# A change to a kernel

A Trainium2 kernel in raw Bass. Each change is traced through the code before it is run; then its result is given, and at the end why.

## The inputs

From the reference program:

~~~python
kernel_name = 'mk_hybrid_d1_jaxref_r8_4a864f'
~~~

The reference program's inputs, by name, type and shape:

~~~text
L0_attn_a_x: float32 [16, 256, 128]
L0_attn_a_attn_circuit_params: float32 [16, 8]
L0_attn_a_ffn_circuit_params: float32 [16]
L0_attn_a_w1: float32 [512, 16]
L0_attn_a_b1: float32 [512]
L0_attn_a_w2: float32 [128, 512]
L0_attn_a_b2: float32 [128]
L0_attn_a_gamma1: float32 [128]
L0_attn_a_beta1: float32 [128]
L0_attn_a_gamma2: float32 [128]
L0_attn_a_beta2: float32 [128]
L0_attn_b_Wq: float32 [128, 128]
L0_attn_b_Wk: float32 [128, 128]
L0_attn_b_Wv: float32 [128, 128]
L0_attn_b_Wo: float32 [128, 128]
L0_attn_b_bo: float32 [128]
L0_attn_b_w: float32 [16]
L0_attn_b_v: float32 [16]
L0_ffn_W1: float32 [8, 128, 512]
L0_ffn_W2: float32 [8, 512, 128]
L0_ffn_Wg: float32 [128, 8]
L0_ffn_bg: float32 [8]
~~~

## The kernel

This version passes the check below. Parts that the changes do not touch are left out, as marked.

~~~python
from contextlib import ExitStack
import concourse.bass as bass
import concourse.mybir as mybir
import numpy as np
FP32 = mybir.dt.float32
BF16 = mybir.dt.bfloat16
I32 = mybir.dt.int32
U32 = mybir.dt.uint32
ALU = mybir.AluOpType
ACT = mybir.ActivationFunctionType
AX = mybir.AxisListType
P = 128
BATCH, SEQ, C = 16, 256, 128
TOK = BATCH * SEQ
NT = TOK // P
NE, HID = 8, 512
NHC = HID // P
SLOT_TILES = NT + NE
EPS = 1e-5
ROUND = 1.5 * 2.0 ** 23
NQ, FFN = 16, 512
NFC = FFN // P
NH, HD = 16, 8
CT = 4
NCH = NT // CT
SLOTS_EMPTY = 2 * 16
INV_2PI = 1.0 / (2.0 * np.pi)
TWO_PI = float(np.float32(2.0 * np.pi))
TWO_PI_HI = 6.28125
TWO_PI_LO = 2.0 * np.pi - TWO_PI_HI
class Steps:
    def __init__(self, eng, sem, run, per_run):
        self.eng, self.sem, self.base, self.per_run, self.n = eng, sem, run * per_run, per_run, 0
    def __call__(self, ins):
        self.n += 1
        ins.then_inc(self.sem, 1)
        self.eng.wait_ge(self.sem, self.base + self.n)
    def end(self):
        assert self.n == self.per_run
def block_a(nc, x, y, t1, t2, xb, w, const, x_here):
    N = CT * C
    with ExitStack() as stack:
        def sb(name, shape, dt=FP32):
            return stack.enter_context(nc.sbuf_tensor("a_" + name, shape, dt))
        def bank(name, shape):
            return stack.enter_context(nc.psum_tensor("a_" + name, shape, FP32))
        def sem(name):
            return stack.enter_context(nc.semaphore("a_" + name))
        NORMS = ("in", "mid", "out", "moe")
        stats = {n: sb("stats_" + n, [P, CT, 6]) for n in NORMS}
        mv = {n: sb("mv_" + n, [P, CT, 2]) for n in NORMS}
        vare = {n: sb("vare_" + n, [P, CT]) for n in NORMS}
        rstd = {n: sb("rstd_" + n, [P, CT]) for n in NORMS}
        minus_mean = {n: sb("minus_mean_" + n, [P, CT]) for n in NORMS}
        offset = {n: sb("offset_" + n, [P, CT]) for n in NORMS}
        ang = sb("ang", [P, CT * NQ])
        turns = sb("turns", [P, CT * NQ])
        qT = sb("qT", [NQ, CT * P])
        hT = sb("hT", [P, NFC, CT * P])
        xnT = sb("xnT", [P, CT * P])
        qT_bank = bank("qT_bank", [P, CT * P])
        h_bank = [bank(f"h_bank{b}", [P, CT * P]) for b in range(2)]
        ffn_bank = [bank(f"ffn_bank{b}", [P, CT * C]) for b in range(2)]
        xnT_bank = bank("xnT_bank", [P, CT * P])
        moments = {n: sem("moments_" + n) for n in NORMS}
        scales = {n: sem("scales_" + n) for n in NORMS}
        steps = {n: sem("steps_" + n) for n in ("in", "y", "mid", "x1", "q", "z2", "x", "act_y", "act_q")}
        y_ready = sem("y_ready")
        angle_y = sem("angle_y")
        cos_y = sem("cos_y")
        x1_ready = sem("x1_ready")
        angle_q = sem("angle_q")
        cos_q = sem("cos_q")
        x1b_ready = sem("x1b_ready")
        xb_ready = sem("xb_ready")
        q_ready = sem("q_ready")
        qT_psum = sem("qT_psum")
        qT_sbuf = sem("qT_sbuf")
        h_psum = sem("h_psum")
        h_sbuf = sem("h_sbuf")
        ffn_psum = sem("ffn_psum")
        normed_mid, normed_out, scaled_out = sem("normed_mid"), sem("normed_out"), sem("scaled_out")
        xn_ready = sem("xn_ready")
        xnT_psum = sem("xnT_psum")
        xnT_sbuf = sem("xnT_sbuf")
        logits_psum = sem("logits_psum")
        block = stack.enter_context(nc.Block())
        def part(a, c, k=None, cols=None):
            if k is None:
                return a[:, c * N:(c + 1) * N]
            return a[:, c * N + k * C:c * N + (k + 1) * C]
        def in_steps(stages):
            for s in range(NCH + max(lag for _, lag in stages)):
                for f, lag in stages:
                    if 0 <= s - lag < NCH:
                        f(s - lag)
        def tiles(a, c):
            return part(a, c).rearrange("p (t n) -> p t n", t=CT)
        def each_tile(name):
            return const[name][:, :].unsqueeze(1).broadcast_to((P, CT, C))
        @block.vector
        def _(dve):
            def stats_of(n, src, c, step):
                for k in range(CT):
                    last = nc.vector.bn_stats(stats[n][:, k, :], part(src, c, k))
                step(last)
                for k in range(CT):
                    last = nc.vector.bn_aggr(mv[n][:, k, :], stats[n][:, k, :])
                step(last)
                nc.vector.tensor_scalar(minus_mean[n][:, :], mv[n][:, :, 0], -1.0, None, ALU.mult)
                nc.vector.tensor_scalar(vare[n][:, :], mv[n][:, :, 1], EPS, None, ALU.add).then_inc(moments[n], 1)
            def norm_in(c):
                step = Steps(dve, steps["in"], c, 2)
                dve.wait_ge(x_here[c], 16)
                stats_of("in", x, c, step)
                step.end()
            def products_of_y(c):
                step = Steps(dve, steps["mid"], c, HD - 1 + 3)
                dve.wait_ge(cos_y, c + 1)
                heads = part(t1, c).rearrange("p (g d) -> p g d", d=HD)
                for d in range(1, HD):
                    step(nc.vector.tensor_tensor(heads[:, :, d], heads[:, :, d], heads[:, :, d - 1], ALU.mult))
                step(nc.vector.tensor_tensor(part(t2, c), part(y, c), part(t1, c), ALU.add))
                stats_of("mid", t2, c, step)
                step.end()
            def x1_of(c):
                step = Steps(dve, steps["x1"], c, 4)
                dve.wait_ge(normed_mid, c + 1)
                step(nc.vector.tensor_tensor(tiles(t1, c), tiles(t1, c), each_tile("gamma1"), ALU.mult))
                nc.vector.tensor_tensor(tiles(y, c), tiles(t1, c), each_tile("beta1"), ALU.add).then_inc(x1_ready, 1)
                dve.wait_ge(x1_ready, c + 1)
                if c >= 1:
                    dve.wait_ge(qT_psum, c)
                q_cols = part(y, c).rearrange("p (t n) -> p t n", t=CT)[:, :, 0:NQ]
                ang3 = ang[:, :].rearrange("p (t n) -> p t n", t=CT)
                turns3 = turns[:, :].rearrange("p (t n) -> p t n", t=CT)
                step(nc.vector.tensor_scalar(ang3, q_cols, INV_2PI, ROUND, ALU.mult, ALU.add))
                step(nc.vector.tensor_scalar(turns[:, :], ang[:, :], ROUND, None, ALU.subtract))
                step(nc.vector.scalar_tensor_tensor(out=ang3, in0=turns3, scalar=-TWO_PI_HI, in1=q_cols,
                                                    op0=ALU.mult, op1=ALU.add))
                nc.vector.scalar_tensor_tensor(out=turns[:, :], in0=turns[:, :], scalar=-TWO_PI_LO, in1=ang[:, :],
                                               op0=ALU.mult, op1=ALU.add).then_inc(angle_q, 1)
                step.end()
            def products_of_q(c):
                step = Steps(dve, steps["q"], c, 3 + NQ // 4 - 2)
                dve.wait_ge(cos_q, c + 1)
                q4 = ang[:, :].rearrange("p (g d) -> p g d", d=4)
                for d in range(1, 4):
                    step(nc.vector.tensor_tensor(q4[:, :, d], q4[:, :, d], q4[:, :, d - 1], ALU.mult))
                qt = ang[:, :].rearrange("p (t n) -> p t n", n=NQ)
                for g in range(1, NQ // 4):
                    last = nc.vector.tensor_tensor(qt[:, :, 4 * g:4 * g + 4], qt[:, :, 4 * g:4 * g + 4],
                                                   qt[:, :, 4 * g - 1:4 * g].broadcast_to((P, CT, 4)), ALU.mult)
                    if g < NQ // 4 - 1:
                        step(last)
                last.then_inc(q_ready, 1)
                step.end()
            def norm_out(c):
                step = Steps(dve, steps["z2"], c, 3)
                dve.wait_ge(ffn_psum, c + 1)
                dve.wait_ge(x1b_ready, c + 1)
                step(nc.vector.tensor_tensor(part(t2, c), ffn_bank[c % 2][:, :], part(t1, c), ALU.add))
                stats_of("out", t2, c, step)
                step.end()
            def x_of(c):
                step = Steps(dve, steps["x"], c, 3)
                dve.wait_ge(scaled_out, c + 1)
                dve.wait_ge(xb_ready, c + 1)
                step(nc.vector.tensor_tensor(part(x, c), part(y, c), part(xb, c), ALU.add))
                stats_of("moe", x, c, step)
                step.end()
            in_steps(((products_of_q, 2), (norm_out, 3), (products_of_y, 1), (norm_in, 0), (x_of, 3), (x1_of, 1)))
        @block.gpsimd
        def _(pool):
            def power(n):
                def stage(c):
                    pool.wait_ge(moments[n], c + 1)
                    nc.gpsimd.tensor_tensor(rstd[n][:, :], vare[n][:, :], const["minus_half"][:, 0:CT],
                                            ALU.pow).then_inc(scales[n], 1)
                    pool.wait_ge(scales[n], 2 * c + 1)
                    nc.gpsimd.tensor_tensor(offset[n][:, :], minus_mean[n][:, :], rstd[n][:, :],
                                            ALU.mult).then_inc(scales[n], 1)
                return stage
            def x_and_beta2(c):
                pool.wait_ge(x_here[c], 16)
                nc.gpsimd.tensor_tensor(tiles(xb, c), tiles(x, c), each_tile("beta2"), ALU.add).then_inc(xb_ready, 1)
            def x1_and_b2(c):
                pool.wait_ge(x1_ready, c + 1)
                nc.gpsimd.tensor_tensor(tiles(t1, c), tiles(y, c), each_tile("b2"), ALU.add).then_inc(x1b_ready, 1)
            def scale_out(c):
                pool.wait_ge(normed_out, c + 1)
                nc.gpsimd.tensor_tensor(tiles(y, c), tiles(y, c), each_tile("gamma2"), ALU.mult).then_inc(scaled_out, 1)
            def angles_of_y(c):
# ... lines 194 to 203 stand in the diff
            def cosines_of_y(c):
                step = Steps(act, steps["act_y"], c, 1)
                act.wait_ge(angle_y, c + 1)
                step(nc.scalar.activation(part(t2, c), part(t1, c), ACT.Abs))
                nc.scalar.activation(part(t1, c), part(t2, c), ACT.Sin, bias=const["half_pi"][:, 0:1],
                                     scale=-1.0).then_inc(cos_y, 1)
            def cosines_of_q(c):
                step = Steps(act, steps["act_q"], c, 1)
                act.wait_ge(angle_q, c + 1)
# ... lines 213 to 225 stand in the diff
            def normed(n, dst, src, ready):
                def stage(c):
                    act.wait_ge(scales[n], 2 * c + 2)
                    for k in range(CT):
                        last = nc.scalar.activation(part(dst, c, k), part(src, c, k), ACT.Identity,
# ... lines 231 to 239 stand in the diff
                pe.wait_ge(q_ready, c + 1)
                for k in range(CT):
                    last = nc.tensor.transpose(qT_bank[0:NQ, k * P:(k + 1) * P], ang[:, k * NQ:(k + 1) * NQ],
                                               const["ident"][:, :])
                last.then_inc(qT_psum, 1)
                pe.wait_ge(qT_sbuf, c + 1)
                for f in range(NFC):
                    if c * NFC + f >= 2:
                        pe.wait_ge(h_sbuf, c * NFC + f - 1)
                    nc.tensor.matmul(h_bank[f % 2][:, :], const["w1T"][:, f * P:(f + 1) * P], qT[:, :],
                                     start=True, stop=True).then_inc(h_psum, 1)
                pe.wait_ge(h_sbuf, (c + 1) * NFC)
                if c >= 2:
                    pe.wait_ge(steps["z2"], 3 * (c - 2) + 1)
                for k in range(CT):
                    for f in range(NFC):
                        last = nc.tensor.matmul(ffn_bank[c % 2][:, k * C:(k + 1) * C], hT[:, f, k * P:(k + 1) * P],
                                                const["w2T"][:, f, :], start=(f == 0), stop=(f == NFC - 1))
                last.then_inc(ffn_psum, 1)
            def turn_xn(c):
                pe.wait_ge(xn_ready, c + 1)
                if c >= 1:
                    pe.wait_ge(xnT_sbuf, c)
                for k in range(CT):
                    last = nc.tensor.transpose(xnT_bank[:, k * P:(k + 1) * P], part(t2, c, k), const["ident"][:, :])
                last.then_inc(xnT_psum, 1)
            def logits(c):
                pe.wait_ge(xnT_sbuf, c + 1)
                for k in range(CT):
# ... lines 269 to 275 stand in the diff
        best = stack.enter_context(nc.sbuf_tensor(tag + "best", [P, NT], FP32))
        isbest = stack.enter_context(nc.sbuf_tensor(tag + "isbest", [P, NT, NE], FP32))
        rankval = stack.enter_context(nc.sbuf_tensor(tag + "rankval", [P, NT, NE], FP32))
        onehot = stack.enter_context(nc.sbuf_tensor(tag + "onehot", [P, NE, NT], BF16))
        tot = stack.enter_context(nc.sbuf_tensor(tag + "tot", [P, NE, NT], FP32))
        cum = stack.enter_context(nc.sbuf_tensor(tag + "cum", [P, NE, NT], FP32))
        cnt = stack.enter_context(nc.sbuf_tensor(tag + "cnt", [P, NE], FP32))
        tiles_a = stack.enter_context(nc.sbuf_tensor(tag + "tiles_a", [P, NE], FP32))
        tiles_e = stack.enter_context(nc.sbuf_tensor(tag + "tiles_e", [P, NE], FP32))
        end_e = stack.enter_context(nc.sbuf_tensor(tag + "end_e", [P, NE], FP32))
        adj = stack.enter_context(nc.sbuf_tensor(tag + "adj", [P, NE], FP32))
        adj2 = stack.enter_context(nc.sbuf_tensor(tag + "adj2", [P, NE], FP32))
        pos = stack.enter_context(nc.sbuf_tensor(tag + "pos", [P, NE, NT], FP32))
        slotf = stack.enter_context(nc.sbuf_tensor(tag + "slotf", [P, NT], FP32))
        past = stack.enter_context(nc.sbuf_tensor(tag + "past", [P, SLOT_TILES, NE], FP32))
        tilef = stack.enter_context(nc.sbuf_tensor(tag + "tilef", [P, SLOT_TILES], FP32))
        pR = stack.enter_context(nc.psum_tensor(tag + "pR", [P, 2, NE * NT], FP32))
        onehot_ready = stack.enter_context(nc.semaphore(tag + "onehot_ready"))
        counts_psum = stack.enter_context(nc.semaphore(tag + "counts_psum"))
        slots_ready = stack.enter_context(nc.semaphore(tag + "slots_ready"))
        scattered = stack.enter_context(nc.semaphore(tag + "scattered"))
        dve_step = stack.enter_context(nc.semaphore(tag + "dve_step"))
        if table is not None:
            dist = stack.enter_context(nc.sbuf_tensor("pt_dist", [P, SEQ], FP32))
            minus_w, ev, top = (stack.enter_context(nc.sbuf_tensor("pt_" + n, [P, NH], FP32))
                                for n in ("minus_w", "ev", "top"))
            grown = stack.enter_context(nc.sbuf_tensor("pt_grown", [P, NH, SEQ], FP32))
            dist_made, dist_ready, grown_made, grown_step, weights, masked = (
                stack.enter_context(nc.semaphore("pt_" + n))
                for n in ("dist_made", "dist_ready", "grown_made", "grown_step", "weights", "masked"))
        block = stack.enter_context(nc.Block())
        @block.vector
        def _(dve):
            done = [0]
            def step(ins):
                done[0] += 1
                ins.then_inc(dve_step, 1)
                dve.wait_ge(dve_step, done[0])
            step(nc.vector.tensor_tensor(logits[:, :, :], const["logits_bank"][:, :].rearrange("p (t e) -> p t e", e=NE),
                                         const["bg"][:, :].unsqueeze(1).broadcast_to((P, NT, NE)), ALU.add))
            step(nc.vector.tensor_reduce(best[:, :], logits[:, :, :], AX.X, ALU.max))
            step(nc.vector.tensor_tensor(isbest[:, :, :], logits[:, :, :],
                                         best[:, :].unsqueeze(2).broadcast_to((P, NT, NE)), ALU.is_equal))
            order = const["order"][:, :].unsqueeze(1).broadcast_to((P, NT, NE))
            step(nc.vector.tensor_tensor(rankval[:, :, :], isbest[:, :, :], order, ALU.mult))
            step(nc.vector.tensor_reduce(best[:, :], rankval[:, :, :], AX.X, ALU.max))
            nc.vector.tensor_tensor(onehot[:, :, :].rearrange("p e t -> p t e"), order,
                                    best[:, :].unsqueeze(2).broadcast_to((P, NT, NE)),
                                    ALU.is_equal).then_inc(onehot_ready, 1)
            if table is not None:
                nc.vector.tensor_scalar(minus_w[:, :], const["w"][:, :], -1.0, None, ALU.mult)
                dve.wait_ge(dist_made, 1)
                nc.vector.tensor_scalar(dist[:, :], dist[:, :], 0.0, None, ALU.max).then_inc(dist_ready, 1)
            dve.wait_ge(counts_psum, 1)
            step(nc.vector.tensor_copy(tot[:, :, :], pR[:, 1, :].rearrange("p (e t) -> p e t", e=NE)))
            flat = "p e t -> p (e t)"
            nc.vector.tensor_tensor_scan(cum[:, :, :].rearrange(flat), tot[:, :, :].rearrange(flat),
                                         const["zero"][:, 0:NE * NT], 0.0, ALU.add, ALU.add)
            step(nc.vector.tensor_reduce(cnt[:, :], tot[:, :, :], AX.X, ALU.add))
            step(nc.vector.tensor_scalar(tiles_a[:, :], cnt[:, :], 1.0 / P, (P - 1) / (2.0 * P), ALU.mult, ALU.add))
            step(nc.vector.tensor_scalar(tiles_e[:, :], tiles_a[:, :], ROUND, ROUND, ALU.add, ALU.subtract))
            step(nc.vector.tensor_tensor_scan(end_e[:, :], tiles_e[:, :], const["zero"][:, 0:NE], 0.0,
                                              ALU.add, ALU.add))
            step(nc.vector.tensor_tensor(adj[:, :], end_e[:, :], tiles_e[:, :], ALU.subtract))
            step(nc.vector.scalar_tensor_tensor(out=adj2[:, :], in0=adj[:, :], scalar=float(P), in1=tot[:, :, 0],
                                                op0=ALU.mult, op1=ALU.add))
            step(nc.vector.tensor_tensor(adj[:, :], adj2[:, :], cum[:, :, 0], ALU.subtract))
            step(nc.vector.tensor_tensor(pos[:, :, :], cum[:, :, :], tot[:, :, :], ALU.subtract))
            step(nc.vector.tensor_tensor(cum[:, :, :], pos[:, :, :], pR[:, 0, :].rearrange("p (e t) -> p e t", e=NE),
                                         ALU.add))
            step(nc.vector.tensor_tensor(pos[:, :, :], cum[:, :, :],
                                         adj[:, :].unsqueeze(2).broadcast_to((P, NE, NT)), ALU.add))
            step(nc.vector.tensor_tensor(cum[:, :, :], pos[:, :, :], onehot[:, :, :], ALU.mult))
            step(nc.vector.tensor_reduce(slotf[:, :], cum[:, :, :].rearrange("p e t -> p t e"), AX.X, ALU.add))
            nc.vector.tensor_copy(const["slot"][:, :], slotf[:, :]).then_inc(slots_ready, 1)
            step(nc.vector.tensor_tensor(past[:, :, :], end_e[:, :].unsqueeze(1).broadcast_to((P, SLOT_TILES, NE)),
                                         const["tileno"][:, :].unsqueeze(2).broadcast_to((P, SLOT_TILES, NE)),
                                         ALU.is_le))
            step(nc.vector.tensor_reduce(tilef[:, :], past[:, :, :], AX.X, ALU.add))
            step(nc.vector.tensor_scalar(const["tile_expert"][:, :], tilef[:, :], float(NE - 1), None, ALU.min))
            if table is not None:
                dve.wait_ge(grown_made, 1 + NH)
                nc.vector.tensor_scalar(top[:, :], ev[:, :], 1.0, float(1.0 / np.sqrt(HD)), ALU.add, ALU.mult)
                nc.vector.tensor_scalar(grown[:, :, :], grown[:, :, :], 1.0, None, ALU.add).then_inc(grown_step, 1)
# ... lines 360 to 363 left out
                nc.vector.tensor_tensor(table[:, :, :], grown[:, :, :],
                                        top[:, :].unsqueeze(2).broadcast_to((P, NH, SEQ)), ALU.mult).then_inc(weights, 1)
        if table is not None:
            @block.scalar
            def _(act):
                nc.scalar.activation(ev[:, :], const["v"][:, :], ACT.Exp).then_inc(grown_made, 1)
                act.wait_ge(dist_ready, 1)
                for h in range(NH):
                    nc.scalar.activation(grown[:, h, :], dist[:, :], ACT.Exp, bias=const["v"][:, h:h + 1],
                                         scale=minus_w[:, h:h + 1]).then_inc(grown_made, 1)
# ... lines 374 to 397 left out
            nc.tensor.matmul(pR[:, 0, :], const["before"][:, :], oh, start=True, stop=True)
            nc.tensor.matmul(pR[:, 1, :], const["ones"][:, :], oh, start=True, stop=True).then_inc(counts_psum, 1)
def expert_tiles(nc, tag, w, const, slots_dram, y_dram):
    U = 4
    assert SLOT_TILES % U == 0
    with ExitStack() as stack:
# ... lines 404 to 425 left out
        def in_steps(eng, stages, begin=None):
            def one(s):
                for f, lag in stages:
                    if 0 <= s - lag < SLOT_TILES:
                        f(s - lag, (s - lag) % U, (s - lag) // U)
            for s in range(FIRST):
                one(s)
            with eng.Fori(0, LOOPED // U) as i:
                if begin is not None:
                    begin(i)
                for k in range(U):
                    for f, lag in stages:
                        j = FIRST + k - lag
                        f(i * U + j, j % U, i + j // U)
            for s in range(FIRST + LOOPED, SLOT_TILES + 3):
                one(s)
# ... lines 442 to 452 left out
        def _(act):
# ... lines 454 to 463 left out
            in_steps(nc.scalar, ((gelu, 1), (copy_y, 3)))
# ... lines 465 to 473 left out
        def _(dve):
# ... lines 475 to 484 left out
            in_steps(nc.vector, ((copy_x, 0), (copy_hidden, 2)))
        @block.tensor
        def _(pe):
# ... lines 488 to 527 left out
            in_steps(nc.tensor, ((turn_x, 0), (up, 1), (turn_hidden, 2), (down, 3)), load_experts)
def combine_and_store(nc, x, y, const, y_dram, gathered, out):
    with ExitStack() as stack:
# ... lines 531 to 542 left out
        def _(dve):
            for c in range(NCH):
                tiles = slice(c * CT, (c + 1) * CT)
                dve.wait_ge(gathered[c], 2 * 16 * CT)
                nc.vector.tensor_tensor(x[:, tiles, :], x[:, tiles, :], y[:, tiles, :], ALU.add).then_inc(added, 1)
# ... lines 548 to 562 left out
def part(a, c, k=None):
    first, n = (c * CT, CT) if k is None else (c * CT + k, 1)
    return a[:, first * C:(first + n) * C]
def layer_norm_stats(nc, stats, mv, vare, src, c, step, moments):
    for k in range(CT):
        last = nc.vector.bn_stats(stats[:, k, :], part(src, c, k))
# ... lines 569 to 572 left out
    nc.vector.tensor_scalar(vare[:, :], mv[:, :, 1], EPS, None, ALU.add).then_inc(moments, 1)
# ... lines 574 to 582 left out
def project(nc, x, y, const, y_dram, gathered, v_ones, q_dram, k_dram, places):
    CHUNK_BATCHES = CT * P // SEQ
    with ExitStack() as stack:
        def sb(name, shape, dt=FP32, n=2):
            return [stack.enter_context(nc.sbuf_tensor(f"p_{name}{p}", shape, dt)) for p in range(n)]
# ... lines 588 to 592 left out
        vare, rstd = sb("vare", [P, CT]), sb("rstd", [P, CT])
# ... lines 594 to 599 left out
        moments, rstd_ready, dve_step = sem("moments"), sem("rstd"), sem("dve_step")
        xn_ready, xnT_psum, xnT_sbuf = sem("xn_ready"), sem("xnT_psum"), sem("xnT_sbuf")
# ... lines 602 to 607 left out
        def _(pool):
# ... lines 609 to 615 left out
            def power(c):
                pool.wait_ge(moments, c + 1)
                nc.gpsimd.tensor_tensor(rstd[c % 2][:, :], vare[c % 2][:, :], const["minus_half"][:, 0:CT],
                                        ALU.pow).then_inc(rstd_ready, 1)
            staged(((gather, 0), (power, 2)))
        @block.vector
        def _(dve):
            def add_and_norm(c):
                step = Steps(dve, dve_step, c, 3)
                dve.wait_ge(gathered[c], 16 * CT)
                step(nc.vector.tensor_tensor(part(x, c), part(x, c),
                                             y[:, c * CT:(c + 1) * CT, :].rearrange("p t c -> p (t c)"), ALU.add))
                layer_norm_stats(nc, stats[c % 2], mv[c % 2], vare[c % 2], x, c, step, moments)
                step.end()
            def xn_of(c):
# ... lines 631 to 633 left out
                for k in range(CT):
                    last = nc.vector.tensor_scalar(fresh[c % 2][:, k * C:(k + 1) * C], part(x, c, k),
                                                   mv[c % 2][:, k, 0:1], rstd[c % 2][:, k:k + 1],
                                                   ALU.subtract, ALU.mult)
                last.then_inc(xn_ready, 1)
            def rest_of(c):
                for n, s in enumerate("qk"):
                    dve.wait_ge(part0_ready, 2 * c + 1 + n)
                    nc.vector.tensor_tensor(rest[s][c % 2][:, :], qk_bank[s][c % 2][:, :], split[s][c % 3][:, 0, :],
                                            ALU.subtract).then_inc(rest_ready, 1)
            def part2_of(c):
                for n, s in enumerate("qk"):
                    dve.wait_ge(part1_ready, 2 * c + 1 + n)
                    nc.vector.tensor_tensor(split[s][c % 3][:, 2, :], rest[s][c % 2][:, :], split[s][c % 3][:, 1, :],
                                            ALU.subtract).then_inc(split_ready, 1)
# ... lines 649 to 655 left out
        def _(act):
# ... lines 657 to 660 left out
            def xn_turned(c):
# ... lines 662 to 671 left out
            staged(((part1_of, 3), (xn_turned, 1), (part0_of, 1)))
# ... lines 673 to 692 left out
        def _(pe):
            def turn(c):
                pe.wait_ge(xn_ready, c + 1)
# ... lines 696 to 715 left out
def attend(nc, const, v_ones, table, q_dram, k_dram, places, ctx_out):
    GAP = 32
    PER = P // GAP
    W = 4
# ... lines 720 to 724 left out
    with ExitStack() as stack:
        def sb(name, shape, dt=FP32):
            return stack.enter_context(nc.sbuf_tensor("t_" + name, shape, dt))
# ... lines 728 to 748 left out
        def in_steps(eng, stages):
            lags = max(lag for _, lag in stages)
            for s in range(NU):
                for f, lag in stages:
                    if s >= lag:
                        f(s - lag, s - lag, 0)
            with eng.Fori(1, BATCH // 2) as i:
                for s in range(NU):
                    for f, lag in stages:
                        f(i * NU + (s - lag), (s - lag) % NU, i if s >= lag else i - 1)
            for s in range(TOTAL, TOTAL + lags):
                for f, lag in stages:
                    if s - lag < TOTAL:
                        f(s - lag, (s - lag) % NU, BATCH // 2 - 1)
# ... lines 763 to 776 left out
        def _(pe):
# ... lines 778 to 838 left out
            in_steps(nc.tensor, ((scores, 0), (turn, 4), (average, 5), (turn_back, 6)))
        @block.vector
        def _(dve):
            def weigh(g, u, pair):
# ... lines 843 to 848 left out
                for k in range(heads):
                    own = slice(k * keys, (k + 1) * keys)
                    last = nc.vector.tensor_tensor_reduce(
                        out=weighted[u % W][:, own], in0=relus[u % 2][:, own], in1=table[:, head + k, SEQ - keys:SEQ],
                        scale=1.0, scalar=0.0, op0=ALU.mult, op1=ALU.max, accum_out=tops[u % W][:, k:k + 1])
                last.then_inc(weighted_done, 1)
            def divide(g, u, pair):
# ... lines 856 to 863 left out
                nc.vector.tensor_tensor(ctx_out[:, bass.ds(done * C, C)].rearrange("p (h d) -> p h d", h=NH),
                                        ctx[:, :, 0:HD], rec[:, :].unsqueeze(2).broadcast_to((P, NH, HD)),
                                        ALU.mult).then_inc(ctx_done, 1)
            nc.vector.memset(ctxT_bank[:, :], 0.0).then_inc(bank_blank, 1)
            in_steps(nc.vector, ((weigh, 0), (divide, 7)))
        @block.gpsimd
        def _(pool):
            def shift(g, u, pair):
# ... lines 872 to 874 left out
                nc.gpsimd.tensor_tensor(view, view, tops[u % W][:, 0:heads].unsqueeze(2).broadcast_to(
                    (P, heads, (tile + 1) * P)), ALU.subtract).then_inc(shifted, 1)
            in_steps(nc.gpsimd, ((shift, 0),))
        @block.scalar
        def _(act):
            def relu(g, u, pair):
# ... lines 881 to 883 left out
                nc.scalar.activation(relus[u % 2][:, :], score_banks[u % 2][:, :], ACT.Relu).then_inc(relu_done, 1)
# ... lines 885 to 899 left out
            in_steps(nc.scalar, ((relu, 0), (exp, 4), (keep_ctxT, 5)))
def attention_out(nc, x, ctx, kept_xn, w, const, logits_bank):
    with ExitStack() as stack:
        def sb(name, shape, dt=FP32):
            return [stack.enter_context(nc.sbuf_tensor(f"o_{name}{p}", shape, dt)) for p in range(2)]
# ... lines 905 to 909 left out
        vare, rstd = sb("vare", [P, CT]), sb("rstd", [P, CT])
        ctxT, xnT = sb("ctxT", [P, CT * P]), sb("xnT", [P, CT * P])
        ctxT_bank, out_bank, xnT_bank = banks("ctxT_bank"), banks("out_bank"), banks("xnT_bank")
        moments, rstd_ready, dve_step, x_plus = sem("moments"), sem("rstd"), sem("dve_step"), sem("x_plus")
        ctxT_psum, ctxT_sbuf, out_psum = sem("ctxT_psum"), sem("ctxT_sbuf"), sem("out_psum")
        xn_ready, xnT_psum, xnT_sbuf, logits_psum = sem("xn_ready"), sem("xnT_psum"), sem("xnT_sbuf"), sem("logits")
        block = stack.enter_context(nc.Block())
        @block.vector
        def _(dve):
            def add_and_norm(c):
# ... lines 920 to 922 left out
                step(nc.vector.tensor_tensor(part(x, c), out_bank[c % 2][:, :], part(x, c), ALU.add))
                layer_norm_stats(nc, stats[c % 2], mv[c % 2], vare[c % 2], x, c, step, moments)
                step.end()
            def xn_of(c):
                dve.wait_ge(rstd_ready, c + 1)
                for k in range(CT):
                    last = nc.vector.tensor_scalar(part(kept_xn, c, k), part(x, c, k), mv[c % 2][:, k, 0:1],
                                                   rstd[c % 2][:, k:k + 1], ALU.subtract, ALU.mult)
                last.then_inc(xn_ready, 1)
            staged(((add_and_norm, 1), (xn_of, 2)))
        @block.gpsimd
        def _(pool):
            def add_bo(c):
                xc = part(x, c).rearrange("p (t n) -> p t n", t=CT)
                nc.gpsimd.tensor_tensor(xc, xc, const["bo"][:, :].unsqueeze(1).broadcast_to((P, CT, C)),
                                        ALU.add).then_inc(x_plus, 1)
            def power(c):
                pool.wait_ge(moments, c + 1)
                nc.gpsimd.tensor_tensor(rstd[c % 2][:, :], vare[c % 2][:, :], const["minus_half"][:, 0:CT],
                                        ALU.pow).then_inc(rstd_ready, 1)
            staged(((add_bo, 0), (power, 1)))
        @block.scalar
        def _(act):
# ... lines 946 to 950 left out
            def xn_turned(c):
# ... lines 952 to 955 left out
            staged(((ctx_turned, 0), (xn_turned, 4)))
        @block.tensor
        def _(pe):
            def turn_ctx(c):
                if c >= 2:
                    pe.wait_ge(ctxT_sbuf, c - 1)
                for k in range(CT):
                    last = nc.tensor.transpose(ctxT_bank[c % 2][:, k * P:(k + 1) * P], part(ctx, c, k),
# ... lines 964 to 973 left out
            def turn_xn(c):
                pe.wait_ge(xn_ready, c + 1)
                if c >= 2:
                    pe.wait_ge(xnT_sbuf, c - 1)
                for k in range(CT):
                    last = nc.tensor.transpose(xnT_bank[c % 2][:, k * P:(k + 1) * P], part(kept_xn, c, k),
                                               const["ident"][:, :])
                last.then_inc(xnT_psum, 1)
            def logits(c):
# ... lines 983 to 988 left out
            staged(((turn_ctx, 0), (turn_xn, 4), (out, 1), (logits, 4)))
# ... lines 990 to 993 left out
def program(nc, ins, out):
# ... lines 995 to 998 left out
    with ExitStack() as stack:
        def sb(name, shape, dt=FP32):
            return stack.enter_context(nc.sbuf_tensor(name, shape, dt))
        x = sb("x", [P, NT * C])
        w = dict(w1=sb("w1", [P, NE * HID]), w2=sb("w2", [P, NE * HID]), wg=sb("wg", [P, NE]))
        const = dict(
            ident=sb("ident", [P, P]), before=sb("before", [P, P], BF16), ones=sb("ones", [P, P], BF16),
            zero=sb("zero", [P, NE * NT]), order=sb("order", [P, NE]), tileno=sb("tileno", [P, SLOT_TILES]),
            minus_half=sb("minus_half", [P, 8]), half_pi=sb("half_pi", [P, 1]),
# ... lines 1008 to 1010 left out
            w1T=sb("w1T", [NQ, FFN]), w2T=sb("w2T", [P, NFC, C]), b1=sb("b1", [P, NFC]))
# ... lines 1012 to 1016 left out
        t2 = sb("t2", [P, NT * C])
# ... lines 1018 to 1024 left out
        x3, t23 = x[:, :].rearrange(view, c=C), t2[:, :].rearrange(view, c=C)
        with ExitStack() as inner:
            const["logits_bank"] = inner.enter_context(nc.psum_tensor("logits_bank", [P, NT * NE], FP32))
            with ExitStack() as scratch:
                y, t1, xb = (scratch.enter_context(nc.sbuf_tensor(n, [P, NT * C], FP32)) for n in ("y", "t1", "xb"))
                block_a(nc, x, y, t1, t2, xb, w, const, x_here)
            route(nc, "r1_", t23, const, slots_dram, slots_empty, table, big_weights)
        expert_tiles(nc, "e1_", w, const, slots_dram, y_dram)
        with ExitStack() as inner:
# ... lines 1034 to 1044 left out
            attend(nc, const, v_ones, table, q_dram, k_dram, places, t2)
        with ExitStack() as inner:
            const["logits_bank"] = inner.enter_context(nc.psum_tensor("logits_bank2", [P, NT * NE], FP32))
            xn2 = inner.enter_context(nc.sbuf_tensor("xn2", [P, NT * C], FP32))
            attention_out(nc, x, t2, xn2, w, const, const["logits_bank"])
# ... lines 1050 to 1052 left out
def setup(nc, ins, x, blank, w, const, rows, slots_dram, x_here, slots_empty, big_here):
    with ExitStack() as stack:
# ... lines 1055 to 1067 left out
        def _(sp):
            nonlocal big
            small = [(const["w1T"][:, :], ins["L0_attn_a_w1"]),
                     (const["w2T"][:, :, :], ins["L0_attn_a_w2"].rearrange("(f p) c -> p f c", p=P)),
                     (const["b1"][:, :], ins["L0_attn_a_b1"]), (w["wg"][:, :], ins["L0_ffn_Wg"])]
# ... lines 1073 to 1094 left out
        def _(pool):
# ... lines 1096 to 1101 left out
            nc.gpsimd.memset(const["minus_half"][:, :], -0.5)
# ... lines 1103 to 1118 left out
def kernel(**inputs):
# ... lines 1120 to 1125 left out
    for name in INPUTS:
# ... lines 1127 to 1129 left out
        if name == "L0_attn_a_b1":
            a = a.reshape(NFC, P).T
# ... lines 1132 to 1138 left out
~~~

## The check

Each version is built for the chip and then run in the instruction-level simulator with its race detector on. The run must end, and the outputs must be finite and agree with the reference within bounds. A version can fail by a data race, a semaphore race, a deadlock, NaN or inf, wrong values, a read of memory that it has not written, or a refusal by the build. The simulator fills memory that was never written with NaN and refuses most reads of bytes that still belong to an earlier tile.

## Change 1, to the kernel above

~~~diff
--- before.py
+++ after.py
@@ -194,10 +194,10 @@
                 step = Steps(pool, steps["y"], c, 2)
                 pool.wait_ge(y_ready, c + 1)
                 step(nc.gpsimd.tensor_scalar(part(t1, c), part(y, c), INV_2PI, ROUND, ALU.mult, ALU.add))
-                step(nc.gpsimd.tensor_scalar(part(t2, c), part(t1, c), ROUND, -TWO_PI, ALU.subtract, ALU.mult))
+                step(nc.gpsimd.tensor_scalar(part(t2, c), part(t1, c), -ROUND, -TWO_PI, ALU.add, ALU.mult))
                 nc.gpsimd.tensor_tensor(part(t1, c), part(t2, c), part(y, c), ALU.add).then_inc(angle_y, 1)
                 step.end()
-            in_steps(((power("out"), 3), (x_and_beta2, 0), (power("mid"), 1), (scale_out, 3), (power("in"), 0),
+            in_steps(((power("out"), 3), (x_and_beta2, 0), (scale_out, 3), (power("mid"), 1), (power("in"), 0),
                       (angles_of_y, 0), (power("moe"), 3), (x1_and_b2, 1)))
         @block.scalar
         def _(act):
@@ -213,13 +213,16 @@
                 step(nc.scalar.activation(turns[:, :], turns[:, :], ACT.Abs))
                 nc.scalar.activation(ang[:, :], turns[:, :], ACT.Sin, bias=const["half_pi"][:, 0:1],
                                      scale=-1.0).then_inc(cos_q, 1)
-            def hidden(c):
+            def q_turned(c):
                 act.wait_ge(qT_psum, c + 1)
                 nc.scalar.copy(qT[:, :], qT_bank[0:NQ, :]).then_inc(qT_sbuf, 1)
-                for f in range(NFC):
-                    act.wait_ge(h_psum, c * NFC + f + 1)
-                    nc.scalar.activation(hT[:, f, :], h_bank[f % 2][:, :], ACT.Relu,
-                                         bias=const["b1"][:, f:f + 1]).then_inc(h_sbuf, 1)
+            def hidden(*fs):
+                def stage(c):
+                    for f in fs:
+                        act.wait_ge(h_psum, c * NFC + f + 1)
+                        nc.scalar.activation(hT[:, f, :], h_bank[f % 2][:, :], ACT.Relu,
+                                             bias=const["b1"][:, f:f + 1]).then_inc(h_sbuf, 1)
+                return stage
             def xn_turned(c):
                 act.wait_ge(xnT_psum, c + 1)
                 nc.scalar.copy(xnT[:, :], xnT_bank[:, :]).then_inc(xnT_sbuf, 1)
@@ -231,9 +234,9 @@
                                                     bias=offset[n][:, k:k + 1], scale=rstd[n][:, k:k + 1])
                     last.then_inc(ready, 1)
                 return stage
-            in_steps(((xn_turned, 4), (hidden, 2), (normed("out", y, t2, normed_out), 3),
-                      (normed("mid", t1, t2, normed_mid), 1), (normed("in", y, x, y_ready), 0), (cosines_of_y, 0),
-                      (normed("moe", t2, x, xn_ready), 3), (cosines_of_q, 1)))
+            in_steps(((q_turned, 2), (normed("out", y, t2, normed_out), 3), (hidden(0, 1, 2), 2),
+                      (normed("mid", t1, t2, normed_mid), 1), (hidden(3), 2), (normed("in", y, x, y_ready), 0),
+                      (normed("moe", t2, x, xn_ready), 4), (cosines_of_q, 1), (xn_turned, 4), (cosines_of_y, 0)))
         @block.tensor
         def _(pe):
             def ffn(c):
@@ -269,7 +272,7 @@
                     last = nc.tensor.matmul(const["logits_bank"][:, (c * CT + k) * NE:(c * CT + k + 1) * NE],
                                             xnT[:, k * P:(k + 1) * P], w["wg"][:, :], start=True, stop=True)
                 last.then_inc(logits_psum, 1)
-            in_steps(((turn_xn, 4), (ffn, 2), (logits, 4)))
+            in_steps(((ffn, 2), (turn_xn, 4), (logits, 4)))
 def route(nc, tag, xn, const, slots_dram, slots_empty, table=None, big_weights=None):
     with ExitStack() as stack:
         logits = stack.enter_context(nc.sbuf_tensor(tag + "logits", [P, NT, NE], FP32))
~~~

### Trace

1. Hunks in order.
 (a) Pool `angles_of_y`: `ROUND, -TWO_PI, subtract, mult` becomes `-ROUND, -TWO_PI, add, mult`; it reads t1 and writes t2.
 (b) Pool order: `scale_out` moves ahead of `power("mid")`; y, rstd/offset mid and their semaphores.
 (c) ACT: `hidden` is split into `q_turned`, `hidden(0, 1, 2)` and `hidden(3)`; qT, qT_bank, hT, h_bank, qT_sbuf, h_psum, h_sbuf.
 (d) ACT order: `normed("out")` sits between `q_turned` and `hidden(0, 1, 2)`; `xn_turned` and `cosines_of_y` go last; `normed("moe", t2, x, xn_ready)` goes from lag 3 to lag 4.
 (e) PE order: `ffn` now precedes `turn_xn`.

2. Hunk (a). Does the arithmetic change? Subtracting ROUND and adding -ROUND are the same fp32 operation, since ROUND = 1.5·2^23 is exact. The operands stay SBUF fp32 on Pool, and no PSUM is involved. The values are the same.

3. Hunk (c). NFC = 4 and c·NFC+f+1 is unchanged, so h_sbuf is still incremented in the order f = 0, 1, 2, 3. For c=0, PE issues f=0 and f=1, waits `h_sbuf` ≥ 1 for f=2 and ≥ 2 for f=3, then ≥ 4 before the second matmuls. ACT waits h_psum 1, 2, 3, then 4. For f=3, bank 1 is rewritten only after h_sbuf 2, the completed read of f=1. For c=1, f=0, PE waits h_sbuf ≥ 3, the read of bank 0 at f=2. For c=7, the last count is 32 on both sides. The banks stay ordered.

4. Can hT be overwritten early? `hidden(0,1,2)` of c+1 waits h_psum 4(c+1)+1, from a PE matmul issued after all matmuls of `ffn(c)`. The Trainium skill says matmuls start and complete in program order, so hT of c has been read by then. qT is covered likewise: `q_turned(c+1)` waits qT_psum c+2, which PE posts after ffn(c).

5. Is there a cycle? NCH = 32/4 = 8. At a middle step s=5, ACT runs q_turned(3), normed out(2), hidden(3) f=0..2, normed mid(4), hidden(3) f=3, normed in(5), normed moe(1), cosines_q(4), xn_turned(1), cosines_y(5).
 - q_turned(3) needs PE transposes, q_ready from DVE products_of_q(3), and cos_q 4 from ACT step 4.
 - normed out(2) needs Pool power out(2) and DVE norm_out(2), which needs ffn_psum 3. That comes from ffn(2), whose hidden f=3 was in ACT step 4.
 - normed mid(4) needs cos_y 5, from ACT step 4.
 - normed in(5) needs DVE norm_in(5), which follows products_of_y(4).
 - normed moe(1) needs Pool power moe(1), at Pool step 4.
 - cosines_q(4) needs x1_of(4), behind x_of(2). That needs scaled_out 3, from Pool scale_out(2), which needs normed_out 3, already issued.
 - xn_turned(1) needs turn_xn(1), behind ffn(3), whose last h_sbuf is already given.
 - cosines_y(5) needs angles_of_y(5), which needs y_ready 6, already given.
 Every producer precedes its consumer, so no cycle appears.

6. Hunk (b). `scale_out(c)` waits `normed_out` c+1, which ACT gives near the start of the same step. Pool's `power("out")` of c+1 overwrites rstd out one step after scale_out(c) has seen normed_out c+1, so the ACT reads are done. For mid, power mid(c+1) waits moments mid c+2, from products_of_y(c+1). On DVE that follows x1_of(c), which waited `normed_mid` c+1. For in, power in(c+1) follows angles_of_y(c), which waited y_ready c+1. All three norms are closed.

7. Hunk (e). `turn_xn(c)` waits xnT_sbuf ≥ c before it rewrites xnT_bank. xn_turned(c+1) waits xnT_psum c+2, given after logits(c) in PE order, so xnT is read before it is rewritten. The new order leaves both waits in place.

8. Hunk (d), the moe lag. rstd["moe"] and offset["moe"] are single buffers: `rstd = {n: sb("rstd_" + n, [P, CT]) ...}`. Who stops Pool's power moe(c+1) from overwriting them before ACT's normed moe(c) has read them? `power` waits only `moments[n]` ≥ c+2 before it writes rstd, then its own scales. Moments moe c+2 comes from DVE x_of(c+1), which waits `scaled_out` c+2. Pool scale_out(c+1) gives that after `normed_out` c+2, posted by ACT normed out(c+1).

9. Where does ACT normed moe(c) stand relative to that signal? With lag 3 it ran in ACT step c+3, before normed out(c+1) in step c+4, so the strict FIFO of ACT plus the chain of step 8 ordered the read before the write. With lag 4 it runs in ACT step c+4, after normed out(c+1). That chain no longer includes the read.

10. Does another chain close it? Take c=0. Pool step 4 runs power out(1), x_and_beta2(4), scale_out(1), power mid(3), power in(4), angles_of_y(4), power moe(1). The latest ACT signal among them is y_ready 5, from normed in(4). ACT issues normed moe(0) directly after normed in(4), so y_ready 5 does not cover it. DVE, up to x_of(1), has waited cos_q 3, cos_y 4, ffn_psum 2 and scaled_out 2. The ACT parts of these are from step 3 or are normed out(1). The xn_ready count is waited on only by PE's turn_xn(0), and its later products (xnT_psum, logits_psum) reach neither Pool nor DVE ahead of power moe(1). Nothing orders the four normed moe(0) reads against the new rstd and offset writes.

11. The last trips: at step 8 `angles_of_y` no longer runs (c=8 is outside NCH). Pool goes from scale_out(5) through power mid(7) to power moe(5) with no y_ready wait, while ACT still has hidden(6), normed mid(7) and hidden f=3 to issue between normed out(5) and normed moe(4). At steps 9 and 10, power moe(6) and (7) face normed moe(5) and (6) alike. ACT's `act.wait_ge(scales[n], 2 * c + 2)` is a lower bound that later counts also satisfy, so it does not protect the read.

12. Are t2 and x safe at the new lag? normed moe(c) writes part c of t2, last read by normed out(c) on ACT itself, and reads part c of x, written by x_of(c) before moments moe c+1. Chunk parts are private, so the fault stays in rstd and offset.

13. Weighing: the read of `rstd["moe"]`/`offset["moe"]` by ACT for chunk c and Pool's write for chunk c+1 are unordered for c = 0 to 6. The missing ordering does not depend on the schedule, and a race detector should report it. Wrong scales could follow, but they would come after the race. The forecast is a data race between Pool and ACT in block_a.

Verdict before the run: it fails with a data race (chance of passing: 4 in 100).

### Result

The version failed with a data race.

~~~text
RaceCondition: Single-core race (core 0)
WRITE(a_rstd_moe) without proper synchronization with prior op READ(a_rstd_moe) which is Activation instruction #82, but this WRITE is only synchronized with Activation instructions through #81.
Prior Instruction I-1263 : ACT Activation wait:S[a_scales_moe]>=2 out=[dt.float32@t2_set:[[4096, 128], [1, 128]]] in=[dt.float32@x_set:[[4096, 128], [1, 128]], dt.float32@a_offset_moe_set:[[4, 128], [1, 1]], dt.float32@a_rstd_moe_set:[[4, 128], [1, 1]], 0] func=ActivationFunctionType.Identity 
Current Instruction I-1022 :  PL TensorTensor wait:S[a_moments_moe]>=2 out=[dt.float32@a_rstd_moe_set:[[4, 128], [1, 4]]] in=[dt.float32@a_vare_moe_set:[[4, 128], [1, 4]], dt.float32@minus_half_set:[[8, 128], [1, 4]]] op=AluOpType.pow  update:S[a_scales_moe]++1
~~~

## Trying a fix

Steps 8 to 11 already found it: `normed("moe")` of c=0 is ACT #82 with scales_moe>=2, while Pool's `pow` for c=1 (moments_moe>=2) knows ACT only through #81. Pool must wait for that read's `xn_ready` count; this also protects offset_moe and keeps lag 4.

~~~diff
--- before.py
+++ after.py
@@ -176,4 +176,6 @@
                 def stage(c):
                     pool.wait_ge(moments[n], c + 1)
+                    if n == "moe" and c >= 1:
+                        pool.wait_ge(xn_ready, c)
                     nc.gpsimd.tensor_tensor(rstd[n][:, :], vare[n][:, :], const["minus_half"][:, 0:CT],
                                             ALU.pow).then_inc(scales[n], 1)
~~~

Count c of `xn_ready` follows all four activations of chunk c-1, so both Pool writes for chunk c come after their reads. The new risk is a cycle. In step c+3 ACT reaches `normed("moe")` of c-1 after `normed("in")` of c+3, whose Pool work precedes `power("moe")`. Its own scales came one Pool step earlier. Count c+1 needs the scales made after this wait, so no uncounted increment races. A second hidden fault remains a small risk. Chance of passing: 93 in 100.

The patched version passed the check.

The pass confirms that the added `xn_ready` wait orders both Pool writes after ACT's reads in the simulator; the patched version was not run on a chip. It cures the fault and keeps lag 4. It gives up some overlap: `power("moe")` of c, and `x1_and_b2` behind it, now wait for `normed("moe")` of c-1 in the same step. Lag 3 for that stage would be another place to mend. No reordering hunk was tested alone.

## Why change 1 failed

The deciding rule is from the code: a single buffer that another engine reads may be rewritten only behind a signal ordered after the last read, and the wait on `scales` is a lower bound that holds no writer back. Before the change, lag 3 put the read ahead of the next `normed_out` in ACT's queue. The Trainium skill's overview calls unsynchronised access to the same memory a real hazard, so a chip could use the wrong scales.

The trace in hindsight. Steps 8 to 10 decided it and hold. Step 11's tail trips, where no `y_ready` wait remains (`power("moe")` of 5 against `normed("moe")` of 4), are consistent with the code, but the failing run stopped at the first pair. The patched version keeps every reordering of the change and the single buffers of all four norms, so its pass supports steps 3 to 7 in the simulator. No second fault was named. The offset buffer that step 13 names beside rstd stands in the message only as an operand of the read, not as the raced buffer; the added wait stands before both writes and covers it too.

To carry over. When a stage on one engine is moved later in a software pipeline, by a larger lag or by its place in the step, recheck each single buffer it reads: find the signal that holds back the next chunk's write and see whether that signal is still issued after the read.
